# A change to a kernel

A Trainium2 kernel in raw Bass. Each change is traced through the code before it is run; then its result is given, and at the end why.

## The inputs

From the reference program:

~~~python
kernel_name = 'mk_seq_postln_d1_jaxref_r2_29f903'
_drawn_inputs = setup_inputs
def setup_inputs(seed: int=0):
    np.random.seed(seed)
    _w = jnp.asarray
    def _L0_attn_setup():
        import jax, jax.numpy as jnp
        import numpy as np
        B, S, D = (8, 2048, 512)
        H, DK, DV, L = (8, 64, 64, 128)
        key = jax.random.key(seed)
        ks = jax.random.split(key, 6)
        x = jax.random.normal(ks[0], (B, S, D), dtype=jnp.float32)
        sd = 1.0 / np.sqrt(D)
        Wq = jax.random.normal(ks[1], (D, H * DK), dtype=jnp.float32) * sd
        Wk = jax.random.normal(ks[2], (D, H * DK), dtype=jnp.float32) * sd
        Wv = jax.random.normal(ks[3], (D, H * DV), dtype=jnp.float32) * sd
        betas = jax.random.normal(ks[4], (1, H, 1, DV), dtype=jnp.float32)
        Wo = jax.random.normal(ks[5], (H * DV, D), dtype=jnp.float32) * (1.0 / np.sqrt(H * DV))
        return {'x': x, 'Wq': Wq, 'Wk': Wk, 'Wv': Wv, 'betas': betas, 'Wo': Wo}
    _L0_attn_in = _L0_attn_setup()
    def _L0_ffn_setup():
        import jax, jax.numpy as jnp
        import numpy as np
        EPS = 1e-05
        def _quantize(W):
            gamma = jnp.mean(jnp.abs(W))
            return jnp.clip(jnp.round(W / (gamma + EPS)), -1.0, 1.0)
        key = jax.random.key(seed)
        k_x, k_w1, k_b1, k_w2, k_b2 = jax.random.split(key, 5)
        n_embd = 512
        d_ff = 4 * n_embd
        B, S = (4, 2048)
        bound1 = 1.0 / np.sqrt(n_embd)
        bound2 = 1.0 / np.sqrt(d_ff)
        x = jax.random.normal(k_x, (B, S, n_embd), dtype=jnp.float32)
        W1 = jax.random.uniform(k_w1, (d_ff, n_embd), jnp.float32, -bound1, bound1)
        b1 = jax.random.uniform(k_b1, (d_ff,), jnp.float32, -bound1, bound1)
        W2 = jax.random.uniform(k_w2, (n_embd, d_ff), jnp.float32, -bound2, bound2)
        b2 = jax.random.uniform(k_b2, (n_embd,), jnp.float32, -bound2, bound2)
        return {'x': x, 'W1': W1, 'b1': b1, 'W2': W2, 'b2': b2}
    _L0_ffn_in = _L0_ffn_setup()
    _d = {'L0_attn_x': _L0_attn_in['x'], 'L0_attn_Wq': _L0_attn_in['Wq'], 'L0_attn_Wk': _L0_attn_in['Wk'], 'L0_attn_Wv': _L0_attn_in['Wv'], 'L0_attn_betas': _L0_attn_in['betas'], 'L0_attn_Wo': _L0_attn_in['Wo'], 'L0_ffn_W1': _L0_ffn_in['W1'], 'L0_ffn_b1': _L0_ffn_in['b1'], 'L0_ffn_W2': _L0_ffn_in['W2'], 'L0_ffn_b2': _L0_ffn_in['b2']}
    _x0 = _d['L0_attn_x']
    _d['L0_attn_x'] = jax.random.normal(jax.random.fold_in(jax.random.key(seed), 1), (8, 1024, 512), dtype=_x0.dtype)
    del _x0
    return _d
def setup_inputs(seed=0):
    import zlib
    import numpy as np
    out = dict(_drawn_inputs(seed))
    spreads = {}
    factors = {'L0_ffn_b1': 43.484, 'L0_ffn_b2': 64.0}
    for name, (base, spread) in spreads.items():
        noise = np.random.default_rng([zlib.crc32(name.encode()), seed]).standard_normal(out[name].shape)
        drawn = base * np.exp(spread * noise) if base else spread * noise
        out[name] = jnp.asarray(drawn.astype(out[name].dtype))
    for name, factor in factors.items():
        out[name] = (out[name] * factor).astype(out[name].dtype)
    return out
~~~

## The kernel

This version passes the check below. Parts that the changes do not touch are left out, as marked.

~~~python
from contextlib import ExitStack
import concourse.bass as bass
import concourse.mybir as mybir
ALU = mybir.AluOpType
ACT = mybir.ActivationFunctionType
F32 = mybir.dt.float32
F16 = mybir.dt.float16
BF16 = mybir.dt.bfloat16
# ... lines 9 to 16 stand in the diff
TG = 2
LIVE = 2
NX = 4
NH32 = 4
PIECES = 4
# ... lines 22 to 30 stand in the diff
    aturn at_hi at wo res0 bn0 mv0 var0 rstd0 norm0 yturn yt_hi yt yb
    ffn1 relu h_hi h_dve h_pool ffn2 res1 bn1 mv1 var1 rstd1 norm1
"""
def build_program(nc, x, Wq, Wk, Wv, betas, Wo, W1, b1, W2, b2, out):
    B, S, D = x.shape
    H, DV = betas.shape[1], betas.shape[3]
    DK = Wq.shape[1] // H
    F = W1.shape[0]
    KT = D // P
    FT = F // P
    NPAIR = H * DK // P
    NSEG = S // P
    GT = TG * P
    NG = B // TG * NSEG
    DV1 = DV + 1
    assert DK == DV == 64 and D == 512 and H == 8 and B % (TG * LIVE) == 0 and S % P == 0
    ctx = ExitStack()
    with ctx:
        def sb(name, shape, dt=F32):
# ... lines 50 to 55 stand in the diff
        w_hi = {n: sb(f"w{n}_hi", [P, KT, D], F16) for n in "kqvo"}
        w_lo = {n: sb(f"w{n}_lo", [P, KT, D], F16) for n in "kqvo"}
        w1t = sb("w1t", [P, KT, F], F16)
        w2t = sb("w2t", [P, FT, D], F16)
        arena = sb("arena", [P, 4, 2048], F32)
        ident32 = sb("ident32", [P, P])
        ident16 = sb("ident16", [P, P], F16)
        minus16 = sb("minus16", [P, P], F16)
        gate_in = sb("gate_in", [P, D])
        gate_out = sb("gate_out", [P, D])
        b2_all = sb("b2_all", [P, D])
# ... lines 67 to 70 left out
        ws = sb("wscalars", [P, 40])
        gs = sb("gscalars", [P, NG, 16])
        rows = sb("rows", [P, NX, TG, D])
# ... lines 74 to 82 left out
        v_hi = sb("v_hi", [P, TG, D], F16)
        v_lo = sb("v_lo", [P, TG, D], F16)
# ... lines 85 to 91 left out
        at_hi = sb("at_hi", [P, TG, KT, P], F16)
        at_lo = sb("at_lo", [P, TG, KT, P], F16)
        mem = sb("mem", [P, LIVE * TG, NPAIR, 2 * DV1])
        row_max = sb("row_max", [P, TG, H])
        exp_bias = sb("exp_bias", [P, TG, H])
        row_sum = sb("row_sum", [P, TG, H])
        inv_sum = sb("inv_sum", [P, TG, H])
# ... lines 99 to 104 stand in the diff
        rstd = sb("rstd", [P, 2, TG])
        flat = arena[:].rearrange("p a b -> p (a b)")
        h_hi = flat[:, 0:2048].bitcast(F16).rearrange("p (f t) -> p f t", f=FT)
        h_lo = flat[:, 2048:4096].bitcast(F16).rearrange("p (f t) -> p f t", f=FT)
        h32 = flat[:, 4096:4096 + NH32 * 512].rearrange("p (b t) -> p b t", b=NH32)
        yt_hi = sb("yt_hi", [P, 2, KT, GT], F16)
        yt_lo = sb("yt_lo", [P, 2, KT, GT], F16)
# ... lines 112 to 117 left out
        INV_W = {"k": 0, "q": 1, "v": 2, "o": 3}
        SCALE_W = {"k": 4, "q": 5, "v": 6, "o": 7}
        WMAX = {"k": 8, "q": 9, "v": 10, "o": 11}
        WALL = {"k": 12, "q": 13, "v": 14, "o": 15}
        SUM_PART = {1: 16, 2: 20}
        SUM_ROW, SUM_ALL = {1: 24, 2: 25}, {1: 26, 2: 27}
        ABOVE, BELOW = {1: 28, 2: 29}, {1: 30, 2: 31}
        H_INV, H_SCALE, H_SCALE_Y = 32, 33, 34
        B1_MAX, B1_ALL = 35, 36
        (G_ALL, G_POW, G_INV, G_SCALE, G_Q, G_K, G_V, G_EXP, G_V11, G_RUN, G_AINV, G_ASCALE, G_WO) = range(13)
        def w(i):
            return ws[:, i:i + 1]
        def gcol(g, i):
            return gs[:, g, i:i + 1]
        W_ORDER = "kvqo"
# ... lines 133 to 150 left out
        def for_sum(i):
            return w1t[:, :, (i - 2) * F // 2:(i - 1) * F // 2].bitcast(F32)
# ... lines 153 to 155 left out
        block = ctx.enter_context(nc.Block())
        @block.tensor
        def _(pe):
# ... lines 159 to 167 left out
            def turn_x(g, t):
# ... lines 169 to 175 left out
                for k in range(KT):
                    ins = pe.transpose(ps[:, k], rows[:, g % NX, t, k * P:(k + 1) * P], ident32[:])
                ins.then_inc(sem["xturn"], 1)
                bank_free[b] = (sem["xt"], by_t(g, t))
            def project_qk(g, n, j):
# ... lines 181 to 184 left out
                if g == 0:
                    pe.wait_ge(sem["wsplit"], 2 * W_ORDER.index(n) + j + 1)
# ... lines 187 to 195 left out
            def project_v(g, t):
# ... lines 197 to 200 left out
                if g == 0:
                    pe.wait_ge(sem["wsplit"], 2 * W_ORDER.index("v") + 2)
# ... lines 203 to 223 left out
            def turn_p(g, t, half):
# ... lines 225 to 229 left out
                for i in range(4):
                    ins = pe.transpose(ps[:, i], prob[:, t, 4 * half + i], ident32[:])
                ins.then_inc(sem["pturn"], 1)
                bank_free[b] = (sem["pt"], by_half(g, t, half))
            def turn_sk(g, t):
# ... lines 235 to 238 left out
                for c in range(NPAIR):
                    ins = pe.transpose(banks[b][:, c * P:(c + 1) * P], sk_t[:, c, t * P:(t + 1) * P], ident32[:])
# ... lines 241 to 287 left out
            def turn_att(g, t):
# ... lines 289 to 294 left out
                for k in range(KT):
                    ins = pe.transpose(ps[:, k], a[:, k * P:(k + 1) * P], ident32[:])
                ins.then_inc(sem["aturn"], 1)
                bank_free[b] = (sem["at"], by_t(g, t))
            def project_out(g, t):
# ... lines 300 to 302 left out
                if g == 0 and t == 0:
                    pe.wait_ge(sem["wsplit"], 8)
                pe.wait_ge(sem["at"], by_t(g, t))
# ... lines 306 to 311 left out
            def turn_y(g, t):
# ... lines 313 to 317 left out
                for k in range(KT):
                    ins = pe.transpose(ps[:, k], rows[:, g % NX, t, k * P:(k + 1) * P], ident32[:])
                ins.then_inc(sem["yturn"], 1)
                bank_free[b] = (sem["yt"], by_t(g, t))
            def ffn_up(g, j):
# ... lines 323 to 326 left out
                if n < 2:
                    pe.wait_ge(sem["wput"], NBLOCKS)
# ... lines 329 to 337 left out
            def ffn_down(g, t, piece):
# ... lines 339 to 344 left out
                elif piece == 0:
                    pe.wait_ge(sem["bias_col"], 1)
                pe.wait_ge(sem["h_dve"], 4 * g + piece + 1)
                pe.wait_ge(sem["h_pool"], 4 * g + piece + 1)
                for f in range(piece * FT // PIECES, (piece + 1) * FT // PIECES):
                    pe.matmul(banks[own][:], h_hi[:, f, toks], w2t[:, f, :], start=f == 0, stop=False)
                    ins = pe.matmul(banks[own][:], h_lo[:, f, toks], w2t[:, f, :], start=False, stop=f == FT - 1)
                if piece == PIECES - 1:
                    ins.then_inc(sem["ffn2"], 1)
# ... lines 354 to 359 stand in the diff
                    pe.wait_ge(sem["ident16"], 1)
                if n >= 2:
                    pe.wait_ge(sem["wput"], n - 1)
                pe.wait_ge(sem["above"], n + 1)
                if n % 2:
                    pe.wait_ge(sem["below_pool"], n // 2 + 1)
                else:
                    pe.wait_ge(sem["below"], n // 2 + 1)
                for j in range(4):
                    cols = slice(j * P, (j + 1) * P)
# ... lines 370 to 385 stand in the diff
            scores(0, 1, 1)
            turn_p(0, 0, 1)
            project_v(0, 1)
            read_memory(0, 0)
            turn_sk(0, 1)
            turn_w(0)
            turn_w(1)
            attend(0, 0)
            turn_w(2)
            read_memory(0, 1)
            turn_p(0, 1, 0)
            turn_w(3)
            turn_p(0, 1, 1)
            turn_w(4)
            turn_att(0, 0)
            turn_w(5)
            update_memory(0, 0)
            turn_w(6)
            turn_x(1, 0)
            turn_w(7)
            turn_w(8)
            turn_w(9)
            project_out(0, 0)
# ... lines 409 to 415 stand in the diff
                update_memory(g - 1, 1)
                project_qk(g, "k", 0)
                ffn_up(g - 2, 7)
                turn_y(g - 1, 0)
                project_qk(g, "k", 1)
                ffn_down(g - 2, 0, 0)
                if g == 1:
                    turn_w(20)
                    turn_w(21)
# ... lines 425 to 427 left out
                if g == 1:
                    turn_w(22)
                    turn_w(23)
# ... lines 431 to 433 left out
                if g == 1:
                    turn_w(24)
                    turn_w(25)
# ... lines 437 to 439 left out
                if g == 1:
                    turn_w(26)
                    turn_w(27)
# ... lines 443 to 445 left out
                if g == 1:
                    turn_w(28)
                    turn_w(29)
                scores(g, 1, 0)
                ffn_down(g - 2, 1, 1)
                if g == 1:
                    turn_w(30)
                    turn_w(31)
# ... lines 454 to 474 left out
                turn_att(g, 0)
                turn_x(g + 1, 1)
                ffn_up(g - 1, 5)
                project_out(g, 0)
        @block.vector
        def _(dve):
            def group_max(g):
# ... lines 482 to 497 stand in the diff
                    ins = dve.tensor_scalar(gcol(g, G_POW).bitcast(U32), gcol(g, G_ALL).bitcast(U32), EXPONENT, None,
                                            ALU.bitwise_and)
                if level == 2:
                    ins = dve.tensor_scalar(gcol(g, G_INV), gcol(g, G_POW), 2.0 ** -14, None, ALU.mult)
                if level == 3:
                    ins = dve.reciprocal(gcol(g, G_SCALE), gcol(g, G_INV))
                ins.then_inc(sem["xscale"], 1)
            def scalars(g, level):
# ... lines 506 to 508 left out
                before = gcol(g - LIVE, G_POW if seg == 1 else G_RUN) if seg else gcol(g, G_POW)
                if level == 0:
                    if g == 0:
                        dve.wait_ge(sem["wscale"], 3)
                    dve.wait_ge(sem["xscale"], 4 * g + 4)
                    dve.tensor_scalar(gcol(g, G_Q), gcol(g, G_INV), w(INV_W["q"]), None, ALU.mult)
                    dve.tensor_scalar(gcol(g, G_K), gcol(g, G_INV), w(INV_W["k"]), None, ALU.mult)
                    dve.tensor_scalar(gcol(g, G_V), gcol(g, G_INV), w(INV_W["v"]), None, ALU.mult)
                    dve.tensor_tensor(gcol(g, G_RUN), gcol(g, G_POW), before, ALU.max).then_inc(sem["sc0"], 1)
                elif level == 1:
                    dve.wait_ge(sem["sc0"], g + 1)
                    dve.tensor_scalar(gcol(g, G_EXP), gcol(g, G_Q), gcol(g, G_K), DK ** -0.5 * 2.0 ** 48, ALU.mult, ALU.mult)
                    dve.tensor_scalar(gcol(g, G_V11), gcol(g, G_V), 2.0 ** 11, None, ALU.mult)
                    dve.tensor_scalar(gcol(g, G_AINV), gcol(g, G_RUN), w(INV_W["v"]), 2.0 ** 11, ALU.mult,
                                      ALU.mult).then_inc(sem["sc1"], 1)
                else:
                    if g == 0:
                        dve.wait_ge(sem["wscale"], 4)
                    dve.wait_ge(sem["sc1"], g + 1)
                    dve.reciprocal(gcol(g, G_ASCALE), gcol(g, G_AINV))
                    dve.tensor_scalar(gcol(g, G_WO), gcol(g, G_AINV), w(INV_W["o"]), None, ALU.mult).then_inc(sem["sc2"], 1)
            def xt_split(g, t):
# ... lines 531 to 537 left out
                dve.scalar_tensor_tensor(out=xt_lo[:, :, toks], in0=ps, scalar=gcol(g, G_SCALE), in1=xt_hi[:, :, toks],
                                         op0=ALU.mult, op1=ALU.subtract).then_inc(sem["xt"], 1)
            def qk_split(g, n, j):
# ... lines 541 to 547 left out
                if count == 1:
                    dve.wait_ge(sem["ones"], 1)
# ... lines 550 to 552 left out
                for e, own in enumerate(halves):
                    if n == "q":
                        ins = dve.scalar_tensor_tensor(out=q_both[halves[1 - e], pairs, e], in0=ps[own], scalar=2.0 ** -24,
                                                       in1=q_both[own, pairs, e], op0=ALU.mult, op1=ALU.subtract)
                    else:
                        ins = dve.scalar_tensor_tensor(out=k_lo[own, pairs, e], in0=ps[own], scalar=2.0 ** -24,
                                                       in1=k_hi[own, pairs, e], op0=ALU.mult, op1=ALU.subtract)
# ... lines 560 to 572 left out
                dve.scalar_tensor_tensor(out=dst, in0=exp_tmp[:], scalar=1.0, in1=relu_tmp[:], op0=ALU.min,
                                         op1=ALU.add).then_inc(sem["elu"], 1)
            def v_split(g, t):
# ... lines 576 to 580 left out
                dve.scalar_tensor_tensor(out=v_lo[:, t], in0=banks[bank_of["v", g, t]][:], scalar=2.0 ** -24, in1=v_hi[:, t],
                                         op0=ALU.mult, op1=ALU.subtract).then_inc(sem["v"], 1)
            def score_max(g, t, half):
# ... lines 584 to 588 left out
                dve.tensor_reduce(row_max[:, t, hs], ps, AX_X, ALU.max).then_inc(sem["rowmax"], 1)
                if g == 0:
                    dve.wait_ge(sem["sc1"], 1)
# ... lines 592 to 594 left out
                dve.tensor_scalar(exp_bias[:, t, hs], row_max[:, t, hs], gcol(g, G_EXP), -1.0, ALU.mult,
                                  ALU.mult).then_inc(sem["exp_bias"], 1)
            def p_split(g, t, half):
# ... lines 598 to 602 left out
                dve.scalar_tensor_tensor(out=pt_lo[:, t, hs], in0=ps, scalar=2.0 ** 13, in1=pt_hi[:, t, hs], op0=ALU.mult,
                                         op1=ALU.subtract).then_inc(sem["pt"], 1)
            def invert_sums(g, t):
# ... lines 606 to 608 left out
                dve.reciprocal(inv_sum[:, t], row_sum[:, t]).then_inc(sem["invsum"], 1)
            def scale_sums(g, t):
# ... lines 611 to 613 left out
                dve.tensor_scalar(dot_scale[:, t], inv_sum[:, t], gcol(g, G_V11), None, ALU.mult).then_inc(sem["mix"], 1)
            def read_scale(g, t):
                if g >= NG:
                    return
                for j in range(2):
# ... lines 619 to 622 left out
                    dve.reciprocal(inv_den[:, t, hs], heads[:, :, DV]).then_inc(sem["den"], 1)
# ... lines 624 to 626 left out
                    dve.tensor_tensor(att_mem[:, t, hs], heads[:, :, 0:DV],
                                      inv_den[:, t, hs].unsqueeze(2).to_broadcast([P, 4, DV]),
                                      ALU.mult).then_inc(sem["attm"], 1)
            def att_scale(g, t):
# ... lines 631 to 637 left out
                dve.tensor_tensor(att_dot[:, t], ps, dot_scale[:, t].unsqueeze(2).to_broadcast([P, H, DV]),
                                  ALU.mult).then_inc(sem["attd"], 1)
            def mem_add(g, t):
# ... lines 641 to 643 left out
                for j in range(2):
# ... lines 645 to 651 left out
                    for rs, cs in ((slice(0, DK), slice(0, DV1)), (slice(DK, P), slice(DV1, 2 * DV1))):
                        m = mem[rs, live * TG + t, 2 * j:2 * j + 2, cs]
                        ins = dve.tensor_tensor(m, ps[rs, :, cs], m, ALU.add)
# ... lines 655 to 662 left out
            def at_split(g, t):
# ... lines 664 to 667 left out
                dve.scalar_tensor_tensor(out=at_lo[:, t], in0=ps, scalar=gcol(g, G_ASCALE), in1=at_hi[:, t], op0=ALU.mult,
                                         op1=ALU.subtract).then_inc(sem["at"], 1)
            def residual(g, t, which):
# ... lines 671 to 673 left out
                if which == 0:
                    dve.wait_ge(sem["wo"], by_t(g, t))
                    ins = dve.scalar_tensor_tensor(out=r, in0=banks[bank_of["wo", g, t]][:], scalar=gcol(g, G_WO), in1=r,
                                                   op0=ALU.mult, op1=ALU.add)
                else:
                    dve.wait_ge(sem["yb"], by_t(g, t))
                    dve.wait_ge(sem["ffn2"], by_t(g, t))
                    ins = dve.scalar_tensor_tensor(out=r, in0=banks[6 + t][:], scalar=w(H_INV), in1=r, op0=ALU.mult,
                                                   op1=ALU.add)
# ... lines 683 to 687 left out
            def normalise(g, t, which):
# ... lines 689 to 692 left out
                dve.tensor_scalar(r, r, mean_var[:, which, t, 0:1], rstd[:, which, t:t + 1], ALU.subtract,
                                  ALU.mult).then_inc(sem[f"norm{which}"], 1)
            def y_split(g, t):
# ... lines 696 to 700 left out
                dve.scalar_tensor_tensor(out=yt_lo[:, g % 2, :, toks], in0=ps, scalar=2.0 ** 9, in1=yt_hi[:, g % 2, :, toks],
                                         op0=ALU.mult, op1=ALU.subtract).then_inc(sem["yt"], 1)
# ... lines 703 to 708 left out
                if g and j == 0:
                    dve.wait_ge(sem["ffn2"], by_t(g - 1, 1))
                dve.wait_ge(sem["relu"], n + 1)
                dve.tensor_copy(hi, h32[:, n % NH32]).then_inc(sem["h_hi"], 1)
                if j % 2 == 0:
                    dve.wait_ge(sem["h_hi"], n + 1)
                    dve.tensor_tensor(lo, h32[:, n % NH32], hi, ALU.subtract).then_inc(sem["h_dve"], 1)
# ... lines 716 to 733 stand in the diff
                dve.scalar_tensor_tensor(out=w_lo[n][:, :, cols], in0=raw[n][:, :, cols], scalar=w(SCALE_W[n]),
                                         in1=w_hi[n][:, :, cols], op0=ALU.mult, op1=ALU.subtract).then_inc(sem["wsplit"], 1)
            def threshold(m):
# ... lines 737 to 743 stand in the diff
            def compare(n):
                m, i, b = block_place(n)
                src = ffn_raw(m, i)[:, b * 512:(b + 1) * 512]
                if n % 16 == 0:
                    dve.wait_ge(sem["threshold"], m)
                if b == 0:
                    dve.wait_ge(*ffn_raw_loaded(m, i))
                if n >= 2:
                    dve.wait_ge(sem["wturn"], n - 1)
                dve.tensor_scalar(wabove[:, n % 2, :], src, w(ABOVE[m]), None, ALU.is_gt).then_inc(sem["above"], 1)
                if n % 2 == 0:
                    dve.tensor_scalar(wbelow[:, n % 2, :], src, w(BELOW[m]), None, ALU.is_lt).then_inc(sem["below"], 1)
            def ffn_scale():
                dve.wait_ge(sem["bias_turn"], 1)
# ... lines 758 to 765 stand in the diff
                dve.wait_ge(sem["hs_chain"], 2)
                dve.tensor_scalar(w(H_INV), w(H_INV), 2.0 ** -14, None, ALU.mult).then_inc(sem["hs_chain"], 1)
                dve.wait_ge(sem["hs_chain"], 3)
                dve.reciprocal(w(H_SCALE), w(H_INV)).then_inc(sem["hs_chain"], 1)
                dve.wait_ge(sem["hs_chain"], 4)
                dve.tensor_scalar(w(H_SCALE_Y), w(H_SCALE), 2.0 ** -9, None, ALU.mult)
                dve.tensor_scalar(b1_scaled[:], b1_col[:], w(H_SCALE), None, ALU.mult).then_inc(sem["hscale"], 1)
            def gates():
                dve.wait_ge(sem["gate_exp"], 1)
                dve.tensor_scalar(gate_out[:], gate_out[:], 1.0, None, ALU.add).then_inc(sem["gate_chain"], 1)
                dve.wait_ge(sem["gate_chain"], 1)
                dve.reciprocal(gate_in[:], gate_out[:]).then_inc(sem["gate_chain"], 1)
                dve.wait_ge(sem["gate_chain"], 2)
                dve.tensor_scalar(gate_out[:], gate_in[:], -1.0, 1.0, ALU.mult, ALU.add).then_inc(sem["gates"], 1)
            dve.wait_ge(sem["ident"], 1)
# ... lines 781 to 799 stand in the diff
            w_split("v", 0)
            w_split("v", 1)
            qk_split(0, "k", 0)
            w_split("q", 0)
            qk_split(0, "k", 1)
            w_split("q", 1)
# ... lines 806 to 811 stand in the diff
            scalars(0, 2)
# ... lines 813 to 818 stand in the diff
            gates()
            w_split("o", 1)
            ffn_scale()
            score_max(0, 1, 0)
            score_max(0, 1, 1)
            p_split(0, 0, 0)
            invert_sums(0, 0)
# ... lines 826 to 858 left out
            threshold(2)
# ... lines 860 to 862 left out
            for g in range(1, NG + 2):
                h_split(g - 2, 6)
                mem_add(g - 1, 1)
                group_max(g + 1)
                qk_split(g, "k", 0)
                h_split(g - 2, 7)
                y_split(g - 1, 0)
                qk_split(g, "k", 1)
                if g == 1:
# ... lines 872 to 877 stand in the diff
                    compare(23)
                    compare(24)
                at_split(g - 1, 1)
                x_scale(g + 1, 1)
                qk_split(g, "q", 1)
                if g == 1:
                    compare(25)
# ... lines 885 to 937 left out
        def _(act):
            def xt_split(g, t):
# ... lines 940 to 942 left out
                act.wait_ge(sem["xscale"], 4 * g + 4)
# ... lines 944 to 946 left out
                act.activation(xt_hi[:, :, t * P:(t + 1) * P], ps, ACT.Copy, scale=gcol(g, G_SCALE)).then_inc(sem["xt_hi"], 1)
            def qk_split(g, n, j):
# ... lines 949 to 960 left out
                scale = gcol(g, G_Q if n == "q" else G_K)
                if g == 0:
                    act.wait_ge(sem["sc1"], 1)
# ... lines 964 to 967 left out
            def v_split(g, t):
# ... lines 969 to 974 left out
                else:
                    act.wait_ge(sem["ones"], 1)
                act.wait_ge(sem["vproj"], by_t(g, t))
                act.activation(v_hi[:, t], banks[b][:], ACT.Copy, scale=2.0 ** -24)
                act.activation(v1[:, t, :, 0:DV], banks[b][:].rearrange("p (h v) -> p h v", h=H), ACT.Copy,
                               scale=gcol(g, G_V)).then_inc(sem["v1"], 1)
            def exponentials(g, t, half):
# ... lines 982 to 988 left out
                for i in range(4):
                    h = 4 * half + i
                    ins = act.activation(prob[:, t, h], ps[:, i], ACT.Exp, scale=gcol(g, G_EXP), bias=exp_bias[:, t, h:h + 1],
# ... lines 992 to 1008 left out
            def at_split(g, t):
# ... lines 1010 to 1012 left out
                act.wait_ge(sem["sc2"], g + 1)
# ... lines 1014 to 1016 left out
                act.activation(at_hi[:, t], ps, ACT.Copy, scale=gcol(g, G_ASCALE)).then_inc(sem["at_hi"], 1)
            def y_split(g, t):
# ... lines 1019 to 1023 left out
                elif g == 1:
                    act.wait_ge(sem["wturn"], NBLOCKS)
                act.wait_ge(sem["yturn"], by_t(g, t))
                act.activation(yt_hi[:, g % 2, :, t * P:(t + 1) * P], ps, ACT.Copy, scale=2.0 ** 9).then_inc(sem["yt_hi"], 1)
            def h_relu(g, j):
# ... lines 1029 to 1032 left out
                if n == 0:
                    act.wait_ge(sem["hscale"], 1)
                    act.wait_ge(sem["wput"], NBLOCKS)
# ... lines 1036 to 1046 left out
            def w_split(n, j):
                cols = slice(j * D // 2, (j + 1) * D // 2)
                act.wait_ge(sem["wscale"], W_ORDER.index(n) + 1)
                act.activation(w_hi[n][:, :, cols], raw[n][:, :, cols], ACT.Copy, scale=w(SCALE_W[n])).then_inc(sem["wsplit_hi"], 1)
            def w_sum(m, i):
# ... lines 1052 to 1057 left out
                if SUM_ORDER.index((m, i)):
                    act.wait_ge(sem["wsum"], SUM_ORDER.index((m, i)))
                act.activation(dst, src, ACT.Abs, accum_out=w(SUM_PART[m] + i)).then_inc(sem["wsum"], 1)
            def put_w(n):
# ... lines 1062 to 1065 left out
                if n == 0:
                    act.wait_ge(sem["wsum"], 8)
                act.wait_ge(sem["wturn"], n + 1)
                act.activation(dst, ps, ACT.Copy).then_inc(sem["wput"], 1)
            def gates():
                act.wait_ge(sem["bload"], 48)
                act.activation(gate_out[:], gate_in[:], ACT.Exp, scale=-1.0).then_inc(sem["gate_exp"], 1)
# ... lines 1073 to 1091 left out
            gates()
# ... lines 1093 to 1121 left out
            for g in range(1, NG + 2):
# ... lines 1123 to 1162 left out
                p_split(g, 1, 0)
                p_split(g, 1, 1)
                xt_split(g + 1, 0)
                h_relu(g - 1, 3)
                h_relu(g - 1, 4)
                at_split(g, 0)
                xt_split(g + 1, 1)
# ... lines 1170 to 1186 stand in the diff
                        last = half * LIVE * NSEG - LIVE + live
                        pool.wait_ge(sem["mem"], by_half(last, t, 1))
                    pool.memset(mem[:, live * TG + t], 0.0).then_inc(sem["reset_fill"], 1)
            def gate_mix(g, t, first):
                if not 0 <= g < NG:
                    return
                a = att_mem[:, t].rearrange("p h v -> p (h v)")
                b = att_dot[:, t].rearrange("p h v -> p (h v)")
                if first:
                    if g == 0 and t == 0:
                        pool.wait_ge(sem["gates"], 1)
                    pool.wait_ge(sem["attm"], by_half(g, t, 1))
                    pool.tensor_tensor(a, a, gate_in[:], ALU.mult).then_inc(sem["gated"], 1)
                    return
                pool.wait_ge(sem["attd"], by_t(g, t))
                pool.tensor_tensor(b, b, gate_out[:], ALU.mult).then_inc(sem["gated"], 1)
                pool.wait_ge(sem["gated"], 2 * by_t(g, t))
                pool.tensor_tensor(a, a, b, ALU.add).then_inc(sem["mixed"], 1)
            def inverse_std(g, t, which):
# ... lines 1206 to 1210 left out
                pool.tensor_scalar(var_eps[:, which, t:t + 1], mean_var[:, which, t, 1:2], EPS, None,
                                   ALU.add).then_inc(sem[f"var{which}"], 1)
# ... lines 1213 to 1215 left out
            def add_bias(g, t):
# ... lines 1217 to 1222 left out
                pool.tensor_tensor(r, r, b2_all[:], ALU.add).then_inc(sem["yb"], 1)
# ... lines 1224 to 1231 left out
            def compare(n):
                m, i, b = block_place(n)
                src = ffn_raw(m, i)[:, b * 512:(b + 1) * 512]
                if n in (1, 17):
                    pool.wait_ge(sem["threshold"], m)
                pool.wait_ge(*ffn_raw_loaded(m, i))
                if n >= 2:
                    pool.wait_ge(sem["wturn"], n - 1)
                pool.tensor_scalar(wbelow[:, n % 2, :], src, w(BELOW[m]), None, ALU.is_lt).then_inc(sem["below_pool"], 1)
            pool.memset(ident32[:], 0.0).then_inc(sem["half"], 1)
            pool.wait_ge(sem["half"], 1)
            pool.affine_select(out=ident32[:], in_=ident32[:], compare_op=ALU.not_equal, fill=1.0, base=0, pattern=[[-1, P]],
# ... lines 1244 to 1261 stand in the diff
            compare(3)
            compare(5)
            gate_mix(0, 1, True)
            compare(7)
            compare(9)
            inverse_std(0, 0, 0)
# ... lines 1268 to 1279 stand in the diff
                gate_mix(g - 1, 1, False)
                if g == 1:
                    compare(23)
                    compare(25)
                    compare(27)
                inverse_std(g - 2, 0, 1)
                inverse_std(g - 1, 1, 0)
# ... lines 1287 to 1301 left out
        def _(sp):
            def load_x(g):
# ... lines 1304 to 1307 left out
                if g >= NX:
                    for t in range(TG):
                        sp.wait_ge(s_out[g % NX][t], 16 * (g // NX))
                if g == NX - 1:
                    sp.wait_ge(sem["wsum"], 8)
                sp.dma_start(rows[:, g % NX], src).then_inc(s_x[g % NX], 16)
            def load_w(n):
                sp.dma_start(raw[n], dram_w[n].rearrange("(k p) n -> p k n", p=P)).then_inc(s_raw[W_AT[n]], 16)
            def load_for_sum(i):
                src = W2.rearrange("(i p) (k f) -> i p k f", p=P, k=KT)[i]
                sp.dma_start(for_sum(i), src).then_inc(s_raw[4 + i], 16)
            def load_ffn_w(m, i):
                before = {(1, 2): "k", (1, 3): "q", (2, 0): "v", (2, 1): "o"}.get((m, i))
                if before:
                    sp.wait_ge(sem["wsplit"], 2 * W_ORDER.index(before) + 2)
                if m == 2 and i >= 2:
                    last = 4 * i + 3
                    sp.wait_ge(sem["above"], last + 1)
                    sp.wait_ge(sem["below"], last // 2 + 1)
                    sp.wait_ge(sem["below_pool"], last // 2 + 1)
                if m == 1:
                    src = W1.rearrange("(i f p) d -> i p f d", i=4, p=P)[i]
                    dst = ffn_raw(m, i).rearrange("p (f d) -> p f d", d=D)
                else:
# ... lines 1332 to 1337 stand in the diff
                b0, seg, _ = place(g)
                sp.wait_ge(sem["norm1"], by_t(g, t))
                sp.dma_start(out[b0 + t, seg * P:(seg + 1) * P, :], rows[:, g % NX, t]).then_inc(s_out[g % NX][t], 16)
            load_x(0)
            for n in "kqv":
                load_w(n)
            sp.dma_start(gate_in[:], betas.rearrange("a h b v -> (a b) (h v)").rearrange("a n -> (a n)")
                         .partition_broadcast(P)).then_inc(sem["bload"], 16)
            sp.dma_start(b2_all[:], b2.partition_broadcast(P)).then_inc(sem["bload"], 16)
            sp.dma_start(b1_rows[:], b1.rearrange("(f p) -> f p", p=P)).then_inc(sem["bload"], 16)
            load_ffn_w(1, 0)
            load_ffn_w(1, 1)
            load_w("o")
            load_for_sum(2)
            load_for_sum(3)
            load_x(1)
            load_x(2)
# ... lines 1355 to 1364 stand in the diff
            for i in range(NX):
                for t in range(TG):
                    sp.wait_ge(s_out[i][t], 16 * (NG // NX))
_INS = ["L0_attn_x", "L0_attn_Wq", "L0_attn_Wk", "L0_attn_Wv", "L0_attn_betas", "L0_attn_Wo",
        "L0_ffn_W1", "L0_ffn_b1", "L0_ffn_W2", "L0_ffn_b2"]
def kernel(**inputs):
    import numpy as np
# ... lines 1372 to 1375 left out
    for name in _INS:
        a = np.ascontiguousarray(inputs[name])
        arrays[f"in_{name}"] = a
        args.append(nc.dram_tensor(f"in_{name}", a.shape, mybir.dt.from_np(a.dtype), kind="ExternalInput").ap())
    shape = inputs["L0_attn_x"].shape
    args.append(nc.dram_tensor("out_rows", shape, F32, kind="ExternalOutput").ap())
# ... lines 1382 to 1384 left out
~~~

## The check

Each version is built for the chip and then run in the instruction-level simulator with its race detector on. The run must end, and the outputs must be finite and agree with the reference within bounds. A version can fail by a data race, a semaphore race, a deadlock, NaN or inf, wrong values, a read of memory that it has not written, or a refusal by the build. The simulator fills memory that was never written with NaN and refuses most reads of bytes that still belong to an earlier tile.

## Change 1, to the kernel above

~~~diff
--- before.py
+++ after.py
@@ -9,8 +9,6 @@
 U32 = mybir.dt.uint32
 AX_X = mybir.AxisListType.X
 AX_XY = mybir.AxisListType.XY
-RMAX = bass.bass_isa.ReduceOp.max
-RADD = bass.bass_isa.ReduceOp.add
 P = 128
 EXPONENT = 0x7F800000
 EPS = 1e-5
@@ -22,9 +20,9 @@
 NBLOCKS = 32
 SEMAPHORES = """
     ident half ident16 ones kzero bload
-    wmax wall wscale wsplit_hi wsplit thr_row thr_all thr_chain threshold wsum above below below_pool
-    wturn wput bias_turn bias_col bias_max bias_all hs_chain hscale gate_exp gate_chain gates
-    amax amax_all xscale sc0 sc1 sc2
+    wmax wrow wchain wall wscale wsplit_hi wsplit thr_row thr_all thr_chain threshold wsum above below below_pool
+    wturn wput bias_turn bias_col bias_max bias_row bias_cell bias_all hs_chain hscale gate_exp gate_chain gates
+    amax amax_row amax_cell amax_all xscale sc0 sc1 sc2
     xturn xt_hi xt kproj qproj kq_hi kq_exp klo qlo k elu vproj v_hi v1 v
     score rowmax exp_bias pexp pturn pt_hi pt skturn skrow
     reset_fill reset mem num den attm invsum mix pv attd gated mixed upd
@@ -50,6 +48,8 @@
             return ctx.enter_context(nc.sbuf_tensor(name, shape, dt))
         sem = {n: ctx.enter_context(nc.semaphore("s_" + n)) for n in SEMAPHORES.split()}
         s_raw = [ctx.enter_context(nc.semaphore(f"s_raw{i}")) for i in range(8)]
+        s_there = [ctx.enter_context(nc.semaphore(f"s_there{i}")) for i in range(2)]
+        s_back = [ctx.enter_context(nc.semaphore(f"s_back{i}")) for i in range(2)]
         s_x = [ctx.enter_context(nc.semaphore(f"s_x{i}")) for i in range(NX)]
         s_out = [[ctx.enter_context(nc.semaphore(f"s_out{i}_{t}")) for t in range(TG)] for i in range(NX)]
         banks = [ctx.enter_context(nc.psum_tensor(f"bank{i}", [P, 512], F32)) for i in range(8)]
@@ -99,6 +99,9 @@
         dot_scale = sb("dot_scale", [P, TG, H])
         inv_den = sb("inv_den", [P, TG, H])
         amax = sb("amax", [P, 2])
+        amax_row = sb("amax_row", [P, P])
+        ones_all = sb("ones_all", [P, P])
+        amax_dram = nc.dram_tensor("amax_dram", [NG, P], F32, kind="Internal").ap()
         stats = sb("stats", [P, 2, TG, 6])
         mean_var = sb("mean_var", [P, 2, TG, 2])
         var_eps = sb("var_eps", [P, 2, TG])
@@ -354,6 +357,35 @@
             def turn_bias():
                 pe.wait_ge(sem["bload"], 48)
                 pe.transpose(banks[6][:, 0:FT], b1_rows[:], ident32[0:FT, 0:FT]).then_inc(sem["bias_turn"], 1)
+            def turn_max(at):
+                n = W_ORDER[at]
+                pe.wait_ge(sem["wmax"], at + 1)
+                pe.transpose(banks[7][0:1, at * P:(at + 1) * P], w(WMAX[n]), ident32[:]).then_inc(sem["wrow"], 1)
+            def spread_max(at):
+                n = W_ORDER[at]
+                if at == 0:
+                    pe.wait_ge(sem["ones"], 1)
+                pe.wait_ge(sem["wchain"], 4 * at + 4)
+                pe.matmul(banks[6][:, 32 + at:33 + at], ones_all[0:1, :], ws[0:1, WALL[n]:WALL[n] + 1], start=True,
+                          stop=True).then_inc(sem["wall"], 1)
+            def turn_amax():
+                pe.wait_ge(sem["amax"], 1)
+                pe.transpose(banks[6][0:1, P:2 * P], amax[:, 0:1], ident32[:]).then_inc(sem["amax_row"], 1)
+            def spread_amax():
+                pe.wait_ge(sem["ones"], 1)
+                pe.wait_ge(sem["amax_cell"], 1)
+                pe.matmul(banks[6][:, 48:49], ones_all[0:1, :], gs[0:1, 0, G_ALL:G_ALL + 1], start=True,
+                          stop=True).then_inc(sem["amax_all"], 1)
+            def sum_all(m):
+                pe.wait_ge(sem["thr_row"], m)
+                pe.matmul(banks[6][:, 40 + m:41 + m], ones_all[:], w(SUM_ROW[m]), start=True, stop=True).then_inc(sem["thr_all"], 1)
+            def turn_bias_max():
+                pe.wait_ge(sem["bias_max"], 1)
+                pe.transpose(banks[6][0:1, 2 * P:3 * P], w(B1_MAX), ident32[:]).then_inc(sem["bias_row"], 1)
+            def spread_bias_max():
+                pe.wait_ge(sem["bias_cell"], 1)
+                pe.matmul(banks[6][:, 44:45], ones_all[0:1, :], ws[0:1, B1_ALL:B1_ALL + 1], start=True,
+                          stop=True).then_inc(sem["bias_all"], 1)
             def turn_w(n):
                 ps = banks[n % 2][:].rearrange("p (j c) -> p j c", j=4)
                 if n == 0:
@@ -370,16 +402,29 @@
                     pe.matmul(ps[:, j], wabove[:, n % 2, cols], ident16[:], start=True, stop=False)
                     ins = pe.matmul(ps[:, j], wbelow[:, n % 2, cols], minus16[:], start=False, stop=True)
                 ins.then_inc(sem["wturn"], 1)
+            turn_amax()
+            spread_amax()
+            turn_max(0)
+            spread_max(0)
             turn_x(0, 0)
             turn_x(0, 1)
             project_qk(0, "k", 0)
+            turn_max(1)
+            spread_max(1)
             project_qk(0, "k", 1)
+            turn_max(2)
+            spread_max(2)
             project_qk(0, "q", 0)
             project_qk(0, "q", 1)
+            turn_max(3)
+            spread_max(3)
             turn_bias()
             scores(0, 0, 0)
             project_v(0, 0)
             scores(0, 0, 1)
+            sum_all(1)
+            turn_bias_max()
+            spread_bias_max()
             turn_p(0, 0, 0)
             scores(0, 1, 0)
             turn_sk(0, 0)
@@ -409,7 +454,10 @@
             turn_w(10)
             turn_w(11)
             turn_x(1, 1)
-            for n in range(12, 20):
+            for n in range(12, 16):
+                turn_w(n)
+            sum_all(2)
+            for n in range(16, 20):
                 turn_w(n)
             for g in range(1, NG + 2):
                 ffn_up(g - 2, 6)
@@ -482,16 +530,28 @@
                 if g >= NG:
                     return
                 dve.wait_ge(s_x[g % NX], 16 * (g // NX + 1))
-                if g >= 2:
-                    dve.wait_ge(sem["amax_all"], g - 1)
+                if g == 2:
+                    dve.wait_ge(sem["amax_row"], 1)
+                elif g > 2:
+                    dve.wait_ge(s_there[g % 2], 16 * ((g - 1) // 2))
                 dve.tensor_reduce(amax[:, g % 2:g % 2 + 1], rows[:, g % NX], AX_XY, ALU.max,
                                   apply_absolute_value=True).then_inc(sem["amax"], 1)
+            def all_max(g):
+                if g >= NG:
+                    return
+                if g == 0:
+                    dve.wait_ge(sem["amax_row"], 1)
+                    dve.tensor_reduce(gs[0:1, 0, G_ALL:G_ALL + 1], banks[6][0:1, P:2 * P], AX_X,
+                                      ALU.max).then_inc(sem["amax_cell"], 1)
+                    return
+                dve.wait_ge(s_back[g % 2], 16 * ((g + 1) // 2))
+                dve.tensor_reduce(gcol(g, G_ALL), amax_row[:], AX_X, ALU.max).then_inc(sem["amax_all"], 1)
             def x_scale(g, level):
                 if g >= NG:
                     return
                 if level == 0:
                     dve.wait_ge(sem["amax_all"], g + 1)
-                    ins = dve.tensor_scalar(gcol(g, G_ALL), gcol(g, G_ALL), 2.0 ** -60, None, ALU.max)
+                    ins = dve.tensor_scalar(gcol(g, G_ALL), gcol(g, G_ALL) if g else banks[6][:, 48:49], 2.0 ** -60, None, ALU.max)
                 else:
                     dve.wait_ge(sem["xscale"], 4 * g + level)
                 if level == 1:
@@ -716,18 +776,23 @@
             def w_max(n):
                 dve.wait_ge(s_raw[W_AT[n]], 16)
                 dve.tensor_reduce(w(WMAX[n]), raw[n], AX_XY, ALU.max, apply_absolute_value=True).then_inc(sem["wmax"], 1)
+            def w_chain(n):
+                at = W_ORDER.index(n)
+                cell = ws[0:1, WALL[n]:WALL[n] + 1]
+                dve.wait_ge(sem["wrow"], at + 1)
+                dve.tensor_reduce(cell, banks[7][0:1, at * P:(at + 1) * P], AX_X, ALU.max).then_inc(sem["wchain"], 1)
+                dve.wait_ge(sem["wchain"], 4 * at + 1)
+                dve.tensor_scalar(cell, cell, 2.0 ** -60, None, ALU.max).then_inc(sem["wchain"], 1)
+                dve.wait_ge(sem["wchain"], 4 * at + 2)
+                dve.tensor_scalar(cell.bitcast(U32), cell.bitcast(U32), EXPONENT, None, ALU.bitwise_and).then_inc(sem["wchain"], 1)
+                dve.wait_ge(sem["wchain"], 4 * at + 3)
+                dve.tensor_scalar(cell, cell, 2.0 ** -14, None, ALU.mult).then_inc(sem["wchain"], 1)
             def w_scale(n):
                 at = W_ORDER.index(n)
+                ps = banks[6][:, 32 + at:33 + at]
                 dve.wait_ge(sem["wall"], at + 1)
-                dve.tensor_scalar(w(WALL[n]), w(WALL[n]), 2.0 ** -60, None, ALU.max).then_inc(sem["wmax"], 1)
-                dve.wait_ge(sem["wmax"], W_STEP[n] + 1)
-                dve.tensor_scalar(w(INV_W[n]).bitcast(U32), w(WALL[n]).bitcast(U32), EXPONENT, None,
-                                  ALU.bitwise_and).then_inc(sem["wmax"], 1)
-                dve.wait_ge(sem["wmax"], W_STEP[n] + 2)
-                dve.tensor_scalar(w(INV_W[n]), w(INV_W[n]), 2.0 ** -14, None, ALU.mult).then_inc(sem["wmax"], 1)
-                dve.wait_ge(sem["wmax"], W_STEP[n] + 3)
-                dve.reciprocal(w(SCALE_W[n]), w(INV_W[n])).then_inc(sem["wscale"], 1)
-            W_STEP = {"k": 1, "v": 5, "q": 9, "o": 13}
+                dve.tensor_copy(w(INV_W[n]), ps)
+                dve.reciprocal(w(SCALE_W[n]), ps).then_inc(sem["wscale"], 1)
             def w_split(n, j):
                 cols = slice(j * D // 2, (j + 1) * D // 2)
                 dve.wait_ge(sem["wsplit_hi"], 2 * W_ORDER.index(n) + j + 1)
@@ -737,7 +802,7 @@
                 dve.wait_ge(sem["wsum"], 4 * m)
                 dve.tensor_reduce(w(SUM_ROW[m]), ws[:, SUM_PART[m]:SUM_PART[m] + 4], AX_X, ALU.add).then_inc(sem["thr_row"], 1)
                 dve.wait_ge(sem["thr_all"], m)
-                dve.tensor_scalar(w(SUM_ALL[m]), w(SUM_ALL[m]), 1.0 / (F * D), EPS, ALU.mult, ALU.add).then_inc(sem["thr_chain"], 1)
+                dve.tensor_scalar(w(SUM_ALL[m]), banks[6][:, 40 + m:41 + m], 1.0 / (F * D), EPS, ALU.mult, ALU.add).then_inc(sem["thr_chain"], 1)
                 dve.wait_ge(sem["thr_chain"], m)
                 dve.tensor_scalar(w(ABOVE[m]), w(SUM_ALL[m]), 0.5, None, ALU.mult)
                 dve.tensor_scalar(w(BELOW[m]), w(SUM_ALL[m]), -0.5, None, ALU.mult).then_inc(sem["threshold"], 1)
@@ -758,8 +823,10 @@
                 dve.tensor_copy(b1_col[:], banks[6][:, 0:FT]).then_inc(sem["bias_col"], 1)
                 dve.wait_ge(sem["bias_col"], 1)
                 dve.tensor_reduce(w(B1_MAX), b1_col[:], AX_X, ALU.max, apply_absolute_value=True).then_inc(sem["bias_max"], 1)
+                dve.wait_ge(sem["bias_row"], 1)
+                dve.tensor_reduce(ws[0:1, B1_ALL:B1_ALL + 1], banks[6][0:1, 2 * P:3 * P], AX_X, ALU.max).then_inc(sem["bias_cell"], 1)
                 dve.wait_ge(sem["bias_all"], 1)
-                dve.tensor_scalar(w(B1_ALL), w(B1_ALL), float(D), None, ALU.add).then_inc(sem["hs_chain"], 1)
+                dve.tensor_scalar(w(B1_ALL), banks[6][:, 44:45], float(D), None, ALU.add).then_inc(sem["hs_chain"], 1)
                 dve.wait_ge(sem["hs_chain"], 1)
                 dve.tensor_scalar(w(H_INV).bitcast(U32), w(B1_ALL).bitcast(U32), EXPONENT, None,
                                   ALU.bitwise_and).then_inc(sem["hs_chain"], 1)
@@ -781,19 +848,23 @@
             dve.tensor_copy(ident16[:], ident32[:])
             dve.tensor_scalar(minus16[:], ident32[:], -1.0, None, ALU.mult).then_inc(sem["ident16"], 1)
             group_max(0)
+            all_max(0)
             for level in range(4):
                 x_scale(0, level)
             for live in range(LIVE):
                 reset_memory(0, live)
             w_max("k")
+            w_chain("k")
             w_scale("k")
             w_split("k", 0)
             w_split("k", 1)
             xt_split(0, 0)
             xt_split(0, 1)
             w_max("v")
+            w_chain("v")
             w_scale("v")
             w_max("q")
+            w_chain("q")
             w_scale("q")
             scalars(0, 0)
             scalars(0, 1)
@@ -806,6 +877,7 @@
             group_max(1)
             qk_split(0, "q", 0)
             w_max("o")
+            w_chain("o")
             w_scale("o")
             qk_split(0, "q", 1)
             w_split("o", 0)
@@ -813,6 +885,7 @@
             score_max(0, 0, 0)
             v_split(0, 0)
             score_max(0, 0, 1)
+            all_max(1)
             for level in range(4):
                 x_scale(1, level)
             threshold(1)
@@ -872,6 +945,7 @@
                     compare(21)
                     compare(22)
                 att_scale(g - 1, 1)
+                all_max(g + 1)
                 x_scale(g + 1, 0)
                 qk_split(g, "q", 0)
                 if g == 1:
@@ -1170,17 +1244,6 @@
                 h_relu(g - 1, 5)
         @block.gpsimd
         def _(pool):
-            def all_max(g):
-                if g >= NG:
-                    return
-                pool.wait_ge(sem["amax"], g + 1)
-                pool.partition_all_reduce(gcol(g, G_ALL), amax[:, g % 2:g % 2 + 1], P, RMAX).then_inc(sem["amax_all"], 1)
-            def w_all_max(n):
-                pool.wait_ge(sem["wmax"], {"k": 1, "v": 5, "q": 9, "o": 13}[n])
-                pool.partition_all_reduce(w(WALL[n]), w(WMAX[n]), P, RMAX).then_inc(sem["wall"], 1)
-            def all_sum(m):
-                pool.wait_ge(sem["thr_row"], m)
-                pool.partition_all_reduce(w(SUM_ALL[m]), w(SUM_ROW[m]), P, RADD).then_inc(sem["thr_all"], 1)
             def fill_memory(half, live):
                 for t in range(TG):
                     if half:
@@ -1244,18 +1307,10 @@
                                channel_multiplier=1).then_inc(sem["ident"], 1)
             pool.memset(minus_half[:], -0.5).then_inc(sem["half"], 1)
             pool.memset(k_lo[:].rearrange("p a b t -> p (a b t)").bitcast(U32), 0)
+            pool.memset(ones_all[:], 1.0)
             pool.memset(v1[:, :, :, DV:DV1], 1.0).then_inc(sem["ones"], 1)
             for live in range(LIVE):
                 fill_memory(0, live)
-            all_max(0)
-            w_all_max("k")
-            w_all_max("v")
-            w_all_max("q")
-            all_max(1)
-            w_all_max("o")
-            all_sum(1)
-            pool.wait_ge(sem["bias_max"], 1)
-            pool.partition_all_reduce(w(B1_ALL), w(B1_MAX), P, RMAX).then_inc(sem["bias_all"], 1)
             compare(1)
             gate_mix(0, 0, True)
             gate_mix(0, 0, False)
@@ -1268,12 +1323,10 @@
             compare(11)
             compare(13)
             compare(15)
-            all_sum(2)
             compare(17)
             compare(19)
             for g in range(1, NG + 2):
                 h_rest(g - 2, 7)
-                all_max(g + 1)
                 add_bias(g - 1, 0)
                 if g == 1:
                     compare(21)
@@ -1332,6 +1385,14 @@
                     src = W2.rearrange("(i p) f -> i p f", p=P)[i]
                     dst = ffn_raw(m, i)
                 sp.dma_start(dst, src).then_inc(ffn_raw_loaded(m, i)[0], 16)
+            def bounce(g):
+                if g >= NG:
+                    return
+                sp.wait_ge(sem["amax"], g + 1)
+                sp.dma_start(amax_dram[g], amax[:, g % 2]).then_inc(s_there[g % 2], 16)
+                sp.wait_ge(s_there[g % 2], 16 * ((g + 1) // 2))
+                sp.wait_ge(sem["amax_all"], g)
+                sp.dma_start(amax_row[:], amax_dram[g].partition_broadcast(P)).then_inc(s_back[g % 2], 16)
             def put_out(g, t):
                 if not 0 <= g < NG:
                     return
@@ -1355,10 +1416,12 @@
             load_ffn_w(1, 2)
             load_ffn_w(2, 0)
             load_ffn_w(1, 3)
+            bounce(1)
             load_ffn_w(2, 1)
             load_ffn_w(2, 2)
             load_ffn_w(2, 3)
             for g in range(1, NG + 2):
+                bounce(g + 1)
                 put_out(g - 2, 0)
                 put_out(g - 2, 1)
                 load_x(g + 2)
~~~

### Trace

1. Inventory, in diff order.
- Constants: RMAX and RADD are removed.
- Semaphores added: wrow, wchain, bias_row, bias_cell, amax_row, amax_cell, `s_there[2]`, `s_back[2]`.
- Buffers added: `amax_row` [P,P], `ones_all` [P,P], DRAM `amax_dram` [NG,P].
- PE: new `turn_max` (bank 7, row 0), `spread_max` (bank 6, cols 32..35), `turn_amax` (bank 6, cols 128..255), `spread_amax` (col 48), `sum_all` (cols 41, 42), `turn_bias_max` (cols 256..383), `spread_bias_max` (col 44).
- PE order: these calls are inserted, and `turn_w` 12..19 is split around `sum_all(2)`.
- DVE: `group_max` waits change; `all_max`, `w_chain` are new; `x_scale`, `w_scale`, `threshold` and `ffn_scale` now read bank 6.
- Pool: all reductions are removed, and a memset of `ones_all` is added.
- SP: `bounce` is added before `load_ffn_w(2,1)` and in the loop.

2. Operand legality. `turn_max` transposes [P,1] fp32 into [1,128] fp32 in PSUM, 512 bytes of one bank. `spread_max` contracts K=1 with 128 output partitions and one column. Both operands are SBUF, and both outputs are PSUM fp32. DVE reads one PSUM tensor per instruction. No Pool or DMA instruction touches PSUM. The two new SBUF tensors add 1 KiB per partition. This closes.

3. Who writes `ones_all`? Pool runs `memset(ones_all)` and then the `v1` memset with `then_inc(sem["ones"], 1)`. `spread_amax` waits `ones` ≥ 1. Both memsets cover all 128 partitions, and each Q7 core takes its own partitions in order, so completion of the second on all cores covers the first. Later PE users follow that wait.

4. Group 0 maximum. DVE `group_max(0)` gives amax=1. PE transposes and sets amax_row=1. DVE reduces bank 6 cols 128..255 and sets amax_cell=1. PE writes col 48 after that wait and sets amax_all=1. DVE `x_scale(0,0)` reads col 48. The next PE write is `turn_max(0)`, in bank 7. The next in bank 6 is `spread_max(0)`, behind wchain ≥ 4, which DVE raises after the col 48 read. The order holds.

5. Weight chain counts. For k: wmax=1, wrow=1, wchain 1..4, wall=1, then `tensor_copy` and `reciprocal` from col 32. For v: `turn_max(1)` waits wmax ≥ 2, and DVE issues `w_max("v")` after `w_scale("k")`. `spread_max(1)` waits wchain ≥ 8, so the k read of bank 6 is done. For q: wmax=3, wchain=12, wall=3. `W_ORDER="kvqo"` matches the DVE sequence k, v, q, o. Bank 7 is rewritten only behind the next wmax, which follows the previous reduce. The inverse scales are powers of two, so a product with 1.0 keeps them.

6. Can the first section deadlock? PE reaches `turn_max(1)` after `project_qk(0,"k",0)`, whose xt and k split DVE has already produced before `w_max("v")`. `turn_max(2)` needs `w_max("q")`, after `w_scale("v")`, which needs the earlier `spread_max(1)`. `turn_max(3)` needs `w_max("o")`, behind `qk_split(0,"q",0)`, whose projection PE has issued. Bank choices for projections are in omitted lines. No cycle shows in the printed lines.

7. The last weight. PE issues `turn_max(3)`, `spread_max(3)`, `turn_bias()`. `spread_max(3)` writes bank 6 col 35 and raises wall to 4. DVE then runs
`dve.tensor_copy(w(INV_W[n]), ps)` and `dve.reciprocal(w(SCALE_W[n]), ps)`, with `ps = banks[6][:, 32 + at:33 + at]`.
Meanwhile `turn_bias` holds only `pe.wait_ge(sem["bload"], 48)` and writes `banks[6][:, 0:FT]`. Does anything make it wait for those reads? bload comes from three SP DMAs queued early, before even the first FFN weight load. wscale = 4 is raised by the reciprocal, but PE does not wait on it here. The next PE to DVE synchronisation comes later, in scores and projections. So the PE write and two DVE reads of the same bank, all quadrants, are unordered.

8. Do the disjoint columns 0..15 and 35 save it? The Trainium skill's "PSUM — Partial Sum Buffer" page states that TensorE writing a bank and quadrant while VectorE reads it raises a collision even at different columns, and that colliding reads mostly return wrong data. The transpose is the next PE instruction after the matmul that releases DVE, so the windows are adjacent as well as unordered. In the old code the bias transpose had no DVE reader of bank 6 before it. This suspicion stays open as a fault.

9. `sum_all(1)` waits thr_row ≥ 1. DVE reads col 41 in `threshold(1)` and only later reaches `ffn_scale`. `turn_bias_max` waits bias_max ≥ 1, after that read and the `b1_col` copy. `spread_bias_max` waits bias_cell. DVE reads col 44 after bias_all. Each of these pairs is ordered. PE stalls here until `ffn_scale`, and DVE needs only `scores(0,0,*)` and `project_v(0,0)` before it, both already issued.

10. `sum_all(2)` comes after `turn_w(15)`. DVE `threshold(2)` reads col 42, and `turn_w(16)` waits above ≥ 17, issued behind that threshold. `ffn_down` reaches bank 6 much later. Ordered.

11. Bounce counts. g=1: amax ≥ 2, s_there[1]=16, amax_all ≥ 1, s_back[1]=16. g=2: s_there[0]=16, amax_all ≥ 2. g=3: s_there[1]=32, amax_all ≥ 3. `group_max(3)` waits s_there[1] ≥ 16, and group 4 waits s_there[0] ≥ 16. With B=8, S=1024, NG=32; g=31 gives 256 for both s_there[1] and s_back[1]. The `amax_row` overwrite waits for the previous reduce. The DRAM read waits for the full increment of the write.

12. SP stalls. `bounce(1)` follows loads that need wsplit ≥ 6, all issued by DVE before `all_max(1)`. In the loop, `bounce(g+1)` needs `group_max(g+1)`, whose rows were loaded one trip earlier. No cycle appears.

13. Weighing. The DRAM bounce and the scalar chains are ordered. The unordered pair is the PE bias transpose into bank 6 against the DVE `w_scale("o")` reads of bank 6. It is present on every build, at the first group. Wrong values would only follow from it. The forecast is a PSUM bank conflict, reported as a race.

Verdict before the run: it fails with a data race (chance of passing: 14 in 100).

### Result

The version failed with a data race.

~~~text
PsumBankConflict: PSUM bank conflict (core 0): DVE READ(bank6) and the earlier PE WRITE(bank6) both use PSUM bank 6, partitions 0-31, and nothing orders them: the earlier instruction is PE instruction #115 and engine DVE is only synchronized with PE instructions through #114.
Prior Instruction I-192 :  PE Matmult wait:S[s_bload]>=48 out=[dt.float32@bank6_set:[[512, 128], [1, 16]]] in=[dt.float32@ident32_set:[[128, 16], [1, 16]], dt.float32@b1_rows_set:[[128, 16], [1, 128]]] start_tensor_calc=True stop_tensor_calc=True is_transpose=True tile_size=(32, 128) tile_position=(0, 0)  update:S[s_bias_turn]++1
Current Instruction I-19635 : DVE TensorCopy wait:S[s_wall]>=4 out=[dt.float32@wscalars_set+3:[[40, 128], [1, 1]]] in=[dt.float32@bank6_set+35:[[512, 128], [1, 1]]] 
~~~

## Trying a fix

Step 7 found it: PE instruction #115, I-192, is `turn_bias` holding only s_bload>=48; DVE I-19635, reading bank6+35 after s_wall>=4, is `w_scale("o")`. The repair can order `turn_bias` after both reads; `wscale` reaching 4 at the reciprocal does.

~~~diff
--- before.py
+++ after.py
@@ -357,4 +357,5 @@
             def turn_bias():
                 pe.wait_ge(sem["bload"], 48)
+                pe.wait_ge(sem["wscale"], 4)
                 pe.transpose(banks[6][:, 0:FT], b1_rows[:], ident32[0:FT, 0:FT]).then_inc(sem["bias_turn"], 1)
             def turn_max(at):
~~~

The reciprocal is the later bank 6 read and raises `wscale` to 4, its final value. Its own wait, wall 4, comes from `spread_max(3)`, already issued before `turn_bias`, so no cycle forms. Other printed bank 6 writes wait on a later DVE result. What remains is the later stall of PE at `turn_bias_max`, which rests partly on the left-out Scalar order, and any fault in the bounce that the first one hid. Chance of passing: 84 in 100.

The patched version passed the check.

The run confirms that the added wait closes the pair and that no second fault shows in the simulator; the patched version was not run on a chip. This cures the fault: `wscale` reaches 4 at the last of the two reads. The overlap of those reads with the bias transpose, and with the PE work queued behind it, is given up. The pass also answers the forecast's doubt over the left-out Scalar order, for the simulator.

## Why change 1 failed

The deciding rule is the PSUM page of the Trainium skill: TensorE writes and VectorE reads are kept apart by bank and quadrant, not by column. Before the change `w_scale` read only SBUF, so no printed DVE read of this bank preceded the bias transpose, and a wait on its operand's load sufficed.

A chip is exposed too: an overlap raises `PSUM_COLLISION` and can spoil the read. Nothing in this version prevents one, but it was not run on a chip.

The trace in hindsight. Step 7 decided it, with step 8 supplying the bank and quadrant rule. Recounted: NG is 32, `s_there[1]` ends at 256, `wchain` is 16 after four weights, and the new SBUF is 1 KiB per partition. Step 8's remark that the old bias transpose had no earlier DVE reader of bank 6 rests partly on left-out lines, as does step 6 on projection banks. Step 9's "DVE needs only" is too narrow: before `ffn_scale` DVE also waits for `sum_all(1)` through `thr_all`, which PE issues just before `turn_bias_max`, for the bounce through `s_back`, for `wsum` and for `gate_exp`. The pass of the patched version, which leaves the bounce as it was, supports steps 11 and 12 in the simulator. The trace named no second fault, and the run showed none.

To carry over. When small PE results are packed into separate columns of one PSUM bank, check that each PE write and each access by another engine to the same bank and quadrant are ordered one way or the other, because a wait on the load of the write's operands does not order them.
